# A change to a kernel

A Trainium2 kernel in raw Bass. Each change is traced through the code before it is run; then its result is given, and at the end why.

## The inputs

From the reference program:

~~~python
kernel_name = 'mk_adj_resnorm_d2_adj_r2_97d3ad'
~~~

The reference program's inputs, by name, type and shape:

~~~text
x: float32 [4096, 128]
adj: float32 [4096, 4096]
L0_gnn_W_proj: float32 [128, 128]
L0_gnn_b_proj: float32 [128]
L0_gnn_W_gcn: float32 [128, 128]
L0_gnn_b_gcn: float32 [128]
L1_gnn_node_weight: float32 [256, 128]
L1_gnn_node_bias: float32 [128]
L1_gnn_edge_weight: float32 [128, 128]
L1_gnn_edge_bias: float32 [128]
~~~

## The kernel

This version passes the check below. Parts that the changes do not touch are left out, as marked.

~~~python
import concourse.bass as bass
from concourse import mybir
from concourse.alu_op_type import AluOpType as ALU
from contextlib import ExitStack
import numpy as np
P = 128
SQ = 32
F = 128
TOP = 350
EPS = 1e-5
# ... lines 11 to 17 stand in the diff
    N = adj.shape[0]
    QUARTERS = P // SQ
    SPAN = N // 4
    BLOCKS = N // P
    CH = 512
    CHUNKS = N // CH
    ROWSETS = CH // SQ
    TILES = CH // P
    ALL_TILES = N // P
    PIECES = N // SPAN
    PCOLS = SPAN // QUARTERS
    HALVES = 2
    HB = PCOLS // HALVES // SQ
    PB = HB * HALVES
    SLOTS = 4
    HSLOTS = 4
    HPC = PIECES * HALVES
# ... lines 35 to 41 stand in the diff
    EARLY = 3
    ctx = ExitStack()
    with ctx:
        def sb(name, shape, dt=f32):
            return ctx.enter_context(nc.sbuf_tensor(name, shape, dt))
# ... lines 47 to 51 left out
        sb("shared", [P, HSLOTS * HB * CH])
        masks = nc.alloc_sbuf_tensor_at("masks", [P, HSLOTS, HB, CH], f32r, offset=shared_at)
        early = nc.alloc_sbuf_tensor_at("early", [P, 2, N], f32, offset=shared_at)
        a_rows = sb("a_rows", [P, SLOTS, ROWSETS, PCOLS])
        a_cols = sb("a_cols", [P, HSLOTS, HB, CH])
        x_rows = sb("x_rows", [P, BLOCKS, F])
        rhs = sb("rhs", [P, BLOCKS, F])
        x1_hi = sb("x1_hi", [P, BLOCKS, F], f32r)
        x1_lo = sb("x1_lo", [P, BLOCKS, F], f32r)
        z_t = sb("z_t", [P, CH])
        lent_at = -(-nc.sbuf_base // SQ) * SQ
        sb("lent", [P, CH + SQ])
        sm_t = nc.alloc_sbuf_tensor_at("sm_t", [P, CH], f32, offset=lent_at)
        b_row = nc.alloc_sbuf_tensor_at("b_row", [1, 3, F], f32, offset=lent_at)
        y_rows = sb("y_rows", [P, TILES, F])
        n_rows = sb("n_rows", [P, 2, TILES, F])
        w_pg = sb("w_pg", [P, 2, F])
        w_pne = sb("w_pne", [P, 3, F])
        b_col = sb("b_col", [P, 2])
        bias_bc = sb("bias_bc", [P, 2, F])
        diag = sb("diag", [P, BLOCKS])
# ... lines 73 to 82 stand in the diff
        over = sb("over", [P, CHUNKS])
        fails = sb("fails", [P, 2])
        flag = sb("flag", [1, 1], i32)
        top8 = sb("top8", [P, MAX8])
        held_at = sb("held_at", [P, 2])
        acc = [pb(f"acc{k}", [P, CH]) for k in range(2)]
        to_rows = pb("to_rows", [P, TILES, F])
# ... lines 90 to 95 stand in the diff
        last_rows = [to_rows[:, 0:PARTS[0][1], :],
                     to_cols[:, 0:PARTS[1][1] * F].rearrange("p (t f) -> p t f", f=F)]
        x_blocks = x.rearrange("(s q b j) f -> s q j b f", q=QUARTERS, b=PB, j=SQ)
        def quarter_of(s, q):
            return a_rows[SQ * q:SQ * (q + 1), s, :, :]
        def quarter_in(rows, s, q):
            span, half = rows
            src = adj[bass.ds(span * SPAN, SPAN), s * SPAN + q * PCOLS:s * SPAN + (q + 1) * PCOLS]
            return src.rearrange("(r h i) k -> h i r k", h=2, i=SQ)[half]
        def rows_out(rows, q):
            span, half = rows
            dst = out[bass.ds(span * SPAN + q * PCOLS, PCOLS), :]
            return dst.rearrange("(m h i) f -> h i m f", h=2, i=SQ)[half]
        def x_of(g, q):
            return x_rows[SQ * q:SQ * (q + 1), g * PB:(g + 1) * PB, :]
        def x_in(g, q):
            return x_blocks[g][q]
        def half_in(slot, h):
            w = PCOLS // HALVES
# ... lines 115 to 121 left out
        def group(t, g):
            return t[:, g * CH:(g + 1) * CH]
        def rows_at(t, rows):
            span, half = rows
            return t[:, bass.ds(span * PB, PB), :].rearrange("p (m h) f -> p m h f", h=2)[:, :, half, :]
        def diag_at(rows, m):
            span, half = rows
            return diag[:, bass.ds(span * PB + 2 * m + half, 1)]
        def by_set(t):
            return t.rearrange("f (q m i) -> f q m i", q=QUARTERS, i=SQ)
        def by_tile(t):
            return t.rearrange("f (m q i) -> f q m i", q=QUARTERS, i=SQ)
        def part_of(cols, at, tiles):
            return cols.rearrange("p (q m i) -> p q m i", q=QUARTERS, i=SQ)[:, :, at:at + tiles, :]\
# ... lines 136 to 141 left out
        g_small = row(3).rearrange("p (k f) -> p k f", f=F)
        g_pick, g_cols, g_gt, g_lt, g_sum, g_x, g_y = (g_small[:, k, :] for k in range(7))
        g_out = n_rows[:, 0, 0, :]
        g_pos = a_cols[:, 0:2, :, :].rearrange("p s b c -> p (s b c)").rearrange("p (b f) -> p b f", f=F)
        g_neg = a_cols[:, 2:4, :, :].rearrange("p s b c -> p (s b c)").rearrange("p (b f) -> p b f", f=F)
# ... lines 147 to 151 left out
        x_loaded = [sem(f"x_loaded{g}") for g in range(PIECES)]
        proj_loaded = sem("proj_loaded")
        gcn_loaded = sem("gcn_loaded")
        wl1_loaded = sem("wl1_loaded")
        a_loaded = [sem(f"a_loaded{k}") for k in range(SLOTS)]
# ... lines 157 to 161 left out
        bias_staged = sem("bias_staged")
        bias_ready = sem("bias_ready")
        turned = [sem("turned_l0"), sem("turned_l1")]
# ... lines 165 to 174 left out
        rows_ready = sem("rows_ready")
        last_summed = sem("last_summed")
        y_ready = sem("y_ready")
        y_step = sem("y_step")
        ln_step = sem("ln_step")
        normed = sem("normed")
        hi_ready = sem("hi_ready")
        lo_ready = sem("lo_ready")
        stored = [sem("stored0"), sem("stored1")]
# ... lines 184 to 205 left out
        def chunks(eng, body):
            body((0, 0, 0), None)
            with eng.Fori(0, (CHUNKS - 2) // 2) as pair:
                body((pair * 2 + 1, pair, 1), (pair * 2, pair, 0))
                body((pair * 2 + 2, pair + 1, 0), (pair * 2 + 1, pair, 1))
            body(LAST, (CHUNKS - 2, CHUNKS // 2 - 1, 0))
        def each_chunk(body):
            every = [(c, c // 2, c % 2) for c in range(CHUNKS - 1)] + [LAST]
            for before, chunk in zip([None] + every, every):
                body(chunk, before)
        def rows_of(layer, chunk):
            return (chunk[1] * -1 + (PIECES - 1), 1 - chunk[2]) if layer else (chunk[1], chunk[2])
        def next_of(chunk):
            c, span, parity = chunk
            return c + 1, span + parity, 1 - parity
        def is_first(c):
            return isinstance(c, int) and c == 0
        GROUPS = BLOCKS // TILES
        turns, hids, rhss = ([(kind, g) for g in range(GROUPS)] for kind in ("turn", "hid", "rhs"))
        USES = turns[:2]
        for k in range(GROUPS):
            USES += hids[k:k + 1] + rhss[max(k - 2, 0):max(k - 1, 0)] + turns[k + 2:k + 3]
        USES += rhss[GROUPS - 2:]
        by_dve = [k == "turn" or (k == "rhs" and g not in (1, 3)) for k, g in USES]
        HEAD = [stage[0][:], stage[1][:], stage[2][:], stage[3][:], to_cols[:],
                to_rows[:].rearrange("p t f -> p (t f)")]
        def bank_of(n):
            return HEAD[n % len(HEAD)]
        def count_of(kind, g):
            n = USES.index((kind, g))
# ... lines 236 to 241 left out
        def g_tiles(eng, body):
            with eng.Fori(0, PIECES) as span:
                with eng.Fori(0, QUARTERS) as q:
                    for e in range(PB // TILES):
# ... lines 246 to 252 left out
        SELECT_STEPS = 2 * ROUNDS + 5
        block = ctx.enter_context(nc.Block())
        @block.gpsimd
        def _(pool):
            nc.gpsimd.memset(ident[:], 0.0).then_inc(zeroed, 1)
            nc.gpsimd.memset(ones[:], 1.0).then_inc(consts, 1)
# ... lines 259 to 270 stand in the diff
                for q in SP_QUARTERS:
                    sp.dma_start(x_of(g, q), x_in(g, q)).then_inc(x_loaded[g], 16)
            def load_piece(rows, s):
                for q in SP_QUARTERS:
                    sp.dma_start(quarter_of(s, q), quarter_in(rows, s, q))\
                        .then_inc(a_loaded[s], 16)
            load_x(0)
            sp.dma_start(w_pg[:, 0, :], w_proj).then_inc(proj_loaded, 16)
            sp.dma_start(b_col[:, 0:1], b_proj.rearrange("(p a) -> p a", a=1)).then_inc(proj_loaded, 16)
            for g in range(1, PIECES):
# ... lines 281 to 286 stand in the diff
            sp.dma_start(w_pne[:, 2, :], edge_w).then_inc(wl1_loaded, 16)
            with nc.allow_non_contiguous_dma(reason="the diagonal"):
                for span in range(PIECES):
                    for q in range(QUARTERS):
                        at = (span * SPAN + q * PCOLS) * (N + 1)
# ... lines 292 to 305 stand in the diff
                sp.wait_ge(normed, CHUNKS + c + 1)
                for q in range(QUARTERS):
                    sp.dma_start(rows_out(rows, q),
                                 n_rows[SQ * q:SQ * (q + 1), parity, :, :]).then_inc(stored[parity], 16)
            def layer1(chunk, before):
                if chunk is LAST:
                    store(before)
                    return
                rows = rows_of(1, next_of(chunk))
                for s in range(PIECES):
                    sp.wait_ge(counted, PIECES * chunk[0] + s + 1)
                    load_piece(rows, s)
                if before:
                    store(before)
            each_chunk(layer1)
            for k, (at, tiles) in enumerate(PARTS):
                sp.wait_ge(normed, NORMS - len(PARTS) + k + 1)
                for q in range(QUARTERS):
                    sp.dma_start(rows_out(rows_of(1, LAST), q)[:, at:at + tiles, :],
                                 n_rows[SQ * q:SQ * (q + 1), LAST[2], at:at + tiles, :]).then_inc(stored[LAST[2]], 16)
            sp.wait_ge(stored[0], 16 * QUARTERS * (CHUNKS // 2))
            sp.wait_ge(stored[1], 16 * QUARTERS * (CHUNKS // 2 + 1))
            with when_failed(sp):
                def g_load0(t, at):
                    sp.wait_ge(g_tile_free, t + 1)
                    sp.dma_start(g_in, adj[bass.ds(t * P, P), :]).then_inc(g_loaded[0], 16)
                    sp.dma_start(g_x, x[bass.ds(t * P, P), :]).then_inc(g_loaded[0], 16)
                def g_load1(t, at):
                    sp.wait_ge(g_tile_free, t + ALL_TILES + 1)
                    sp.dma_start(g_in, adj[bass.ds(t * P, P), :]).then_inc(g_loaded[1], 16)
                    with nc.allow_non_contiguous_dma(reason="the diagonal"):
                        sp.dma_start(diag[:, 0:1], bass.AP(adj.tensor, t * (P * (N + 1)), [[N + 1, P], [1, 1]]))\
                            .then_inc(g_loaded[1], 16)
                    sp.wait_ge(normed, t + NORMS + ALL_TILES + 1)
                    sp.dma_start(out[bass.ds(t * P, P), :], g_out).then_inc(g_stored, 16)
                g_tiles(sp, g_load0)
                g_tiles(sp, g_load1)
                sp.wait_ge(g_stored, 16 * ALL_TILES)
        @block.scalar
        def _(act):
# ... lines 346 to 354 stand in the diff
            for g in range(1, PIECES):
                load_x(g)
            load_piece((0, 0), 0)
            act.wait_ge(consts, 2)
            nc.scalar.activation(signs[:, 0:1], ones[:, 0:1], ACT.Tanh)
            act.wait_ge(proj_loaded, 32)
            for n, (kind, g) in enumerate(USES):
                if by_dve[n]:
                    continue
                act.wait_ge(staged, n + 1)
# ... lines 365 to 372 stand in the diff
            act.wait_ge(gcn_loaded, 32)
            def relu_out(chunk):
                c, q, parity = chunk
                act.wait_ge(half_used[0], HPC * (c + 1))
                nc.scalar.activation(by_tile(z_t[:]), by_set(acc[parity][:]), ACT.Relu, bias=b_col[:, 1:2])\
                    .then_inc(z_ready, 1)
            def high_part(chunk):
                rows = rows_of(0, chunk)
                act.wait_ge(normed, chunk[0] + 1)
                nc.scalar.copy(rows_at(x1_hi, rows), rows_at(x_rows, rows)).then_inc(hi_ready, 1)
# ... lines 383 to 389 stand in the diff
                    act.wait_ge(turned[0], n + 1)
                    if h % HALVES == HALVES - 1 and chunk is not LAST:
# ... lines 392 to 411 stand in the diff
                    act.wait_ge(turned[1], c * HPC + HALVES * (s + 1))
                    nc.scalar.activation(piece, piece, ACT.Sign, accum_out=signs[:, bass.ds(col, 1)])\
                        .then_inc(signed, 1)
                    act.wait_ge(signed, col + 1)
                    nc.scalar.activation(piece, piece, ACT.Relu, scale=-1.0,
                                         accum_out=negs[:, bass.ds(col, 1)]).then_inc(counted, 1)
                    if chunk is not LAST:
                        act.wait_ge(counted, col + 1)
                        load_piece(rows_of(1, next_of(chunk)), s)
            def keep_sums(chunk):
# ... lines 422 to 428 stand in the diff
                               last_acc[part][:, 0:tiles * P].rearrange("f (q m i) -> f q m i", q=QUARTERS, i=SQ))\
                    .then_inc(sums_kept, 1)
            with when_failed(act):
                def g_layer0(t, at):
# ... lines 433 to 436 left out
        def _(dve):
            def turn(layer, c, h):
                s, hs = h // HALVES, h % HSLOTS
                n = c * HPC + h
                if h % HALVES == 0 and not (layer == 1 and is_first(c)):
                    dve.wait_ge(a_loaded[s], 16 * QUARTERS * (c + layer * (CHUNKS - 1) + 1))
                if h >= HSLOTS or not is_first(c):
                    dve.wait_ge(half_used[layer], n + 1 - HSLOTS)
                elif layer == 1:
                    dve.wait_ge(half_used[0], HPC * CHUNKS + n + 1 - HSLOTS)
                nc.vector.transpose(half_out(hs), half_in(s, h % HALVES)).then_inc(turned[layer], 1)
                return n, hs
            for n, (kind, g) in enumerate(USES):
                if not by_dve[n]:
                    continue
                if kind == "rhs" and g in (4, 5, 7):
                    turn(0, 0, (4, 5, 7).index(g))
                dve.wait_ge(staged, n + 1)
                if kind == "turn":
                    nc.vector.tensor_copy(group(feat_t, g), bank_of(n)).then_inc(stage_dve, 1)
# ... lines 457 to 563 stand in the diff
                nc.vector.tensor_copy(by_tile(sm_t[:])[:, :, at:at + tiles, :],
                                      last_acc_m[part][:, 0:tiles * P]
                                      .rearrange("f (q m i) -> f q m i", q=QUARTERS, i=SQ)).then_inc(sums_m_kept, 1)
            def last_norm(part):
                at, tiles = PARTS[part]
                y = y_rows[:, at:at + tiles, :]
                dve.wait_ge(rows_ready, 2 * CHUNKS + part)
                dve.wait_ge(y_step, CHUNKS)
                nc.vector.tensor_tensor(y, y, last_rows[part], ALU.add).then_inc(y_ready, 1)
                dve.wait_ge(y_ready, 2 * CHUNKS + part)
# ... lines 574 to 594 stand in the diff
                                 axis=mybir.AxisListType.X).then_inc(stats_step, 1)
            dve.wait_ge(stats_step, 1)
            nc.vector.reduce_sum(fails[:, 1:2], negs[:], axis=mybir.AxisListType.X).then_inc(stats_step, 1)
            dve.wait_ge(stats_pe, 1)
            nc.vector.tensor_scalar(over[0:SQ, :], stats_at[0:SQ, 0:CHUNKS], float(TOP), None, ALU.is_gt)\
# ... lines 600 to 606 stand in the diff
                .then_inc(stats_step, 1)
            dve.wait_ge(stats_step, 5)
            nc.vector.tensor_scalar(flag[:], over[0:1, 0:1], 0.0, None, ALU.is_gt).then_inc(stats_step, 1)
            last_norm(0)
            last_sums_m(1)
            last_norm(1)
            dve.wait_ge(normed, NORMS)
            dve.wait_ge(stats_step, 6)
            nc.vector.memset(held_at[:], 0.0).then_inc(flag_ready, 1)
            with when_failed(dve):
                def held(signal, value):
# ... lines 618 to 620 left out
                def keep_largest(t):
                    base = t * SELECT_STEPS
                    dve.wait_ge(g_loaded[0], t * 32 + 32)
                    nc.vector.scalar_tensor_tensor(out=g_work, in0=g_in, scalar=0.0, in1=g_in, op0=ALU.max,
                                                   op1=ALU.mult).then_inc(g_squared, 1)
                    dve.wait_ge(g_tanh, t + 1)
                    nc.vector.tensor_copy(g_work, g_kept).then_inc(g_select, 1)
                    with dve.Fori(0, ROUNDS) as r:
                        held(g_select, base + r * 2 + 1)
                        nc.vector.max(top8[:], g_work).then_inc(g_select, 1)
                        held(g_select, base + r * 2 + 2)
                        nc.vector.match_replace(out=g_work, in_to_replace=top8[:], in_values=g_work,
                                                imm_value=0.0).then_inc(g_select, 1)
                    done = base + 2 * ROUNDS
                    held(g_select, done + 1)
                    nc.vector.max(top8[:], g_work).then_inc(g_select, 1)
                    held(g_select, done + 2)
                    nc.vector.memset(top8[:, REST:MAX8], 0.0).then_inc(g_select, 1)
                    held(g_select, done + 3)
# ... lines 640 to 642 left out
                    nc.vector.tensor_tensor(g_kept, g_kept, g_work, ALU.subtract).then_inc(g_select, 1)
                    held(g_select, done + 5)
                def g_contract(layer, u):
                    rows = g_blk(g_kept if layer == 0 else g_in)
                    nc.vector.memset(g_sum, 0.0).then_inc(g_added, 1)
                    with dve.Fori(0, PIECES) as s, dve.Fori(0, PB) as k:
                        n = u * BLOCKS + s * PB + k
                        nc.vector.tensor_copy(g_pick.rearrange("p (q j) -> p q j", j=SQ),
                                              rows[:, bass.ds(s, 1), bass.ds(k, 1), :, :]
# ... lines 652 to 654 left out
                        last = nc.vector.tensor_copy(g_cols, stage[0][:, 0:P])
                        if layer == 1:
                            nc.vector.tensor_scalar(g_gt, stage[0][:, 0:P], 0.0, None, ALU.is_gt)
                            last = nc.vector.tensor_scalar(g_lt, stage[0][:, 0:P], 0.0, None, ALU.is_lt)
                        last.then_inc(g_split, 1)
                        dve.wait_ge(g_product, n + 1)
                        dve.wait_ge(g_added, n + u + 1)
# ... lines 662 to 668 stand in the diff
                    g_contract(0, t)
                    nc.vector.tensor_tensor(g_y, g_sum, bias_bc[:, 1, :], ALU.add).then_inc(g_y_step, 1)
                    dve.wait_ge(g_y_step, t * 2 + 1)
                    nc.vector.scalar_tensor_tensor(out=g_y, in0=g_y, scalar=0.0, in1=g_x, op0=ALU.max,
                                                   op1=ALU.add).then_inc(g_y_step, 1)
# ... lines 674 to 676 left out
                    nc.vector.tensor_copy(g_nodes(*at), to_cols[:, 0:P].rearrange("f (b j) -> f b j", j=SQ))\
                        .then_inc(g_x1_kept, 1)
                    held(g_x1_kept, t + 1)
                    nc.vector.memset(held_at[:, 1:2], 0.0).then_inc(g_tile_free, 1)
                g_tiles(dve, g_layer0)
                with dve.Fori(0, BLOCKS) as b:
                    nc.vector.tensor_copy(g_pick, feat_t[:, bass.ds(b * P, P)]).then_inc(g_w_picked, 1)
                    dve.wait_ge(g_w_product, b + 1)
                    for k, kept in enumerate((g_pos, g_neg, rhs)):
                        last = nc.vector.tensor_copy(kept[:, b, :], stage[0][:, k * F:(k + 1) * F])
                    last.then_inc(g_w_kept, 1)
                dve.wait_ge(g_w_kept, BLOCKS)
                def g_layer1(t, at):
                    dve.wait_ge(g_loaded[1], t * 32 + 32)
                    g_contract(1, t + ALL_TILES)
                    nc.vector.tensor_copy(g_pick.rearrange("f (b j) -> f b j", j=SQ), g_nodes(*at))\
                        .then_inc(g_x1_picked, 1)
                    dve.wait_ge(g_x1_turned, t + 1)
                    nc.vector.tensor_tensor(g_y, g_sum, to_cols[:, 0:P], ALU.add).then_inc(g_y_step, 1)
                    dve.wait_ge(g_y_step, (t + ALL_TILES) * 2 + 1)
                    nc.vector.scalar_tensor_tensor(out=g_y, in0=bias_bc[:, 0, :], scalar=diag[:, 0:1],
                                                   in1=g_y, op0=ALU.mult, op1=ALU.add).then_inc(g_y_step, 1)
                    dve.wait_ge(g_y_step, (t + ALL_TILES) * 2 + 2)
                    g_norm(t + ALL_TILES)
                    held(g_stored, t * 16 + 16)
# ... lines 702 to 704 left out
        def _(pe):
            pe.wait_ge(consts, 2)
            for n, (kind, g) in enumerate(USES):
# ... lines 708 to 710 left out
                if kind == "turn":
                    pe.wait_ge(x_loaded[g * TILES // PB], 16 * QUARTERS)
                    for k in range(TILES):
                        last = nc.tensor.transpose(bank[:, k * P:(k + 1) * P], x_rows[:, g * TILES + k, :], ident[:])
                elif kind == "hid":
# ... lines 716 to 719 left out
                else:
# ... lines 721 to 723 left out
                    for k in range(TILES):
                        last = nc.tensor.matmul(bank[:, k * P:(k + 1) * P], blk(h_t, g * TILES + k),
                                                w_pg[:, 1, :], start=True, stop=True)
                last.then_inc(staged, 1)
            def turn_to_rows(chunk):
# ... lines 729 to 735 stand in the diff
            def layer0(chunk, before):
                c, q, parity = chunk
                if not isinstance(c, int) or c > 1:
                    pe.wait_ge(z_ready, c - 1)
                for h in range(HPC):
# ... lines 741 to 752 stand in the diff
                        last = nc.tensor.matmul(acc[parity][:], rhs[:, b, :], a_cols[:, h % HSLOTS, k, :],
                                                start=(b == 0), stop=(b == BLOCKS - 1))
                    last.then_inc(half_used[0], 1)
                    if h == 0 and before:
                        turn_to_rows(before)
            chunks(pe, layer0)
            def products(sums, sums_m, b, cols, mask):
                nc.tensor.matmul(sums, x_rows[:, b, :], cols, start=(b == 0), stop=(b == BLOCKS - 1))
                nc.tensor.matmul(sums_m, x1_hi[:, b, :], mask, start=(b == 0), stop=False)
                return nc.tensor.matmul(sums_m, x1_lo[:, b, :], mask, start=False, stop=(b == BLOCKS - 1))
            def block_products(parity, h, k):
                return products(acc[parity][:], acc_m[parity][:], h * HB + k, a_cols[:, h % HSLOTS, k, :],
                                masks[:, h % HSLOTS, k, :])
            def weigh(rows, at, tiles):
                for k in range(tiles):
                    nc.tensor.matmul(rows[:, k, :], blk(z_t, at + k), w_pne[:, 2, :], start=True, stop=False)
                    last = nc.tensor.matmul(rows[:, k, :], blk(sm_t, at + k), w_pne[:, 0, :], start=False, stop=True)
                last.then_inc(rows_ready, 1)
            def chunk_rows(chunk):
# ... lines 772 to 777 stand in the diff
                for h in range(HPC):
                    if h == 0:
                        pe.wait_ge(lo_ready, CHUNKS - 1)
                    if h == HPC - HALVES:
                        pe.wait_ge(lo_ready, CHUNKS)
                    pe.wait_ge(masked, h + 1)
                    for k in range(HB):
                        last = block_products(0, h, k)
# ... lines 786 to 791 stand in the diff
                    last_chunk(before)
                    return
                if not before:
                    first_chunk()
                    return
                if not isinstance(c, int) or c > 1:
                    pe.wait_ge(sums_kept, c - 1)
                    pe.wait_ge(sums_m_kept, c - 1)
                for h in range(HPC):
                    pe.wait_ge(masked, c * HPC + h + 1)
                    for k in range(HB):
                        last = block_products(parity, h, k)
# ... lines 804 to 806 left out
            def last_chunk(before):
                apart = HPC - TOGETHER
                def half_products(h, part):
                    at, tiles = PARTS[part]
                    for k in range(HB):
                        last = products(last_acc[part][:, 0:tiles * P], last_acc_m[part][:, 0:tiles * P], h * HB + k,
                                        part_of(a_cols[:, h % HSLOTS, k, :], at, tiles),
                                        part_of(masks[:, h % HSLOTS, k, :], at, tiles))
                    return last
                def part_rows(part):
                    at, tiles = PARTS[part]
                    pe.wait_ge(sums_kept, CHUNKS + part)
                    pe.wait_ge(sums_m_kept, CHUNKS + part)
                    if part == 0:
                        pe.wait_ge(y_ready, 2 * CHUNKS - 1)
                    weigh(last_rows[part], at, tiles)
                pe.wait_ge(sums_kept, LAST[0] - 1)
                pe.wait_ge(sums_m_kept, LAST[0] - 1)
                for h in range(apart):
                    pe.wait_ge(masked, LAST[0] * HPC + h + 1)
# ... lines 827 to 830 left out
                for h in range(apart, HPC):
                    pe.wait_ge(masked, LAST[0] * HPC + h + 1)
# ... lines 833 to 835 left out
                for q in range(QUARTERS):
                    last = nc.tensor.matmul(stats_at[0:SQ, 0:CHUNKS], ident[:, q * SQ:(q + 1) * SQ], chunk_signs[:],
                                            start=(q == 0), stop=(q == QUARTERS - 1))
# ... lines 839 to 849 left out
            with when_failed(pe):
                def g_contract(layer, u):
                    with pe.Fori(0, BLOCKS) as b:
                        n = u * BLOCKS + b
                        pe.wait_ge(g_picked, n + 1)
                        nc.tensor.transpose(stage[0][:, 0:P], g_pick, ident[:]).then_inc(g_turned, 1)
# ... lines 856 to 861 left out
                def g_layer0(t, at):
                    g_contract(0, t)
                    pe.wait_ge(normed, t + NORMS + 1)
                    nc.tensor.transpose(to_cols[:, 0:P], g_out, ident[:]).then_inc(g_row_turned, 1)
# ... lines 866 to 870 left out
                def g_layer1(t, at):
                    g_contract(1, t + ALL_TILES)
                    pe.wait_ge(g_x1_picked, t + 1)
                    nc.tensor.transpose(to_cols[:, 0:P], g_pick, ident[:]).then_inc(g_x1_turned, 1)
# ... lines 875 to 891 left out
~~~

## The check

Each version is built for the chip and then run in the instruction-level simulator with its race detector on. The run must end, and the outputs must be finite and agree with the reference within bounds. A version can fail by a data race, a semaphore race, a deadlock, NaN or inf, wrong values, a read of memory that it has not written, or a refusal by the build. The simulator fills memory that was never written with NaN and refuses most reads of bytes that still belong to an earlier tile.

## Change 1, to the kernel above

~~~diff
--- before.py
+++ after.py
@@ -11,7 +11,7 @@
 MAX8 = 8
 RSQRT_SEED = 0x5F3759DF
 NEWTON = 3
-LN_STEPS = 5 + 3 * NEWTON
+LN_STEPS = 4 + 3 * NEWTON
 def build(nc, x, adj, w_proj, b_proj, w_gcn, b_gcn, node_w, node_b, edge_w, edge_b, out):
     f32, f32r, i32 = mybir.dt.float32, mybir.dt.float32r, mybir.dt.int32
     ACT = mybir.ActivationFunctionType
@@ -35,7 +35,7 @@
     SP_QUARTERS = range(QUARTERS // 2)
     ACT_QUARTERS = range(QUARTERS // 2, QUARTERS)
     LAST = (CHUNKS - 1, CHUNKS // 2 - 1, 1)
-    SQ_POOL = HB * CH * 5 // 8
+    SQ_POOL = HB * CH * 3 // 4
     PARTS = [(0, TILES // 2), (TILES // 2, TILES // 2)]
     TOGETHER = 3
     NORMS = 2 * CHUNKS + 1
@@ -73,10 +73,10 @@
         ident = sb("ident", [P, P])
         ones = sb("ones", [P, P])
         bn = sb("bn", [P, TILES, 6])
-        mean = sb("mean", [P, TILES])
+        mean_var = sb("mean_var", [P, TILES, 2])
         var = sb("var", [P, TILES])
-        root = sb("root", [P, TILES])
-        tmp = sb("tmp", [P, TILES])
+        rstd = sb("rstd", [P, TILES])
+        root_sb = sb("root_sb", [P, 2, TILES])
         signs = sb("signs", [P, CHUNKS * PIECES])
         negs = sb("negs", [P, CHUNKS * PIECES])
         chunk_signs = sb("chunk_signs", [P, CHUNKS])
@@ -90,6 +90,7 @@
         to_cols = pb("to_cols", [P, CH])
         stage = [pb(f"stage{k}", [P, CH]) for k in range(4)]
         acc_m = stage[2:4]
+        root_ps = to_cols[:, CH - 2 * TILES:CH].rearrange("p (k t) -> p k t", t=TILES)
         last_acc = [acc[LAST[2]], stage[0]]
         last_acc_m = [acc_m[LAST[2]], stage[1]]
         stats_at = acc[1 - LAST[2]]
@@ -259,12 +260,20 @@
             pool.wait_ge(zeroed, 1)
             nc.gpsimd.affine_select(out=ident[:], in_=ident[:], compare_op=ALU.not_equal, fill=1.0, base=0,
                                     pattern=[[-1, P]], channel_multiplier=1).then_inc(consts, 1)
+            def low_part(chunk):
+                rows = rows_of(0, chunk)
+                pool.wait_ge(hi_ready, chunk[0] + 1)
+                nc.gpsimd.tensor_tensor(rows_at(x1_lo, rows), rows_at(x_rows, rows), rows_at(x1_hi, rows).bitcast(f32),
+                                        ALU.subtract).then_inc(lo_ready, 1)
             def layer0(chunk, before):
                 for h in range(HPC):
                     part = flat(a_cols, h % HSLOTS)[:, 0:SQ_POOL]
                     pool.wait_ge(turned[0], chunk[0] * HPC + h + 1)
                     nc.gpsimd.tensor_tensor(part, part, part, ALU.mult).then_inc(squared_pool, 1)
-            chunks(pool, layer0)
+                if before:
+                    low_part(before)
+            each_chunk(layer0)
+            low_part(LAST)
         @block.sync
         def _(sp):
             def load_x(g):
@@ -281,6 +290,14 @@
                 load_x(g)
             for s in range(PIECES):
                 load_piece((0, 0), s)
+            def layer0(chunk, before):
+                if chunk is LAST:
+                    return
+                rows = rows_of(0, next_of(chunk))
+                for s in range(PIECES):
+                    sp.wait_ge(turned[0], HPC * chunk[0] + HALVES * (s + 1))
+                    load_piece(rows, s)
+            each_chunk(layer0)
             for k, b in enumerate((node_b, edge_b, b_gcn)):
                 sp.dma_start(b_row[:, k, :], b.rearrange("(a f) -> a f", a=1)).then_inc(wl1_loaded, 16)
             sp.dma_start(w_pne[:, 0:2, :], node_w.rearrange("(s p) f -> p s f", p=P)).then_inc(wl1_loaded, 16)
@@ -292,14 +309,6 @@
                         sp.dma_start(diag[SQ * q:SQ * (q + 1), span * PB:(span + 1) * PB],
                                      bass.AP(adj.tensor, at, [[N + 1, SQ], [SQ * (N + 1), PB]]))\
                             .then_inc(wl1_loaded, 16)
-            def layer0(chunk, before):
-                if chunk is LAST:
-                    return
-                rows = rows_of(0, next_of(chunk))
-                for s in range(PIECES):
-                    sp.wait_ge(turned[0], HPC * chunk[0] + HALVES * (s + 1))
-                    load_piece(rows, s)
-            each_chunk(layer0)
             def store(chunk):
                 c, _, parity = chunk
                 rows = rows_of(1, chunk)
@@ -346,9 +355,11 @@
             def load_x(g):
                 for q in ACT_QUARTERS:
                     act.dma_start(x_of(g, q), x_in(g, q)).then_inc(x_loaded[g], 16)
+            def load_quarter(rows, s, q):
+                act.dma_start(quarter_of(s, q), quarter_in(rows, s, q)).then_inc(a_loaded[s], 16)
             def load_piece(rows, s):
                 for q in ACT_QUARTERS:
-                    act.dma_start(quarter_of(s, q), quarter_in(rows, s, q)).then_inc(a_loaded[s], 16)
+                    load_quarter(rows, s, q)
             load_x(0)
             act.dma_start(w_pg[:, 1, :], w_gcn).then_inc(gcn_loaded, 16)
             act.dma_start(b_col[:, 1:2], b_gcn.rearrange("(p a) -> p a", a=1)).then_inc(gcn_loaded, 16)
@@ -365,8 +376,8 @@
                 if kind == "hid":
                     nc.scalar.activation(group(h_t, g), bank_of(n), ACT.Tanh, bias=b_col[:, 0:1])\
                         .then_inc(stage_act, 1)
-                    if g in (1, 3, 6):
-                        load_piece((0, 0), 1 + (1, 3, 6).index(g))
+                    if 0 < g < GROUPS - 1:
+                        load_quarter((0, 0), (g + 1) // 2, ACT_QUARTERS[(g + 1) % 2])
                 else:
                     nc.scalar.copy(rhs[:, g * TILES:(g + 1) * TILES, :],
                                    bank_of(n).rearrange("p (b f) -> p b f", f=F)).then_inc(stage_act, 1)
@@ -383,7 +394,7 @@
             def layer0(chunk, before):
                 c = chunk[0]
                 for h in range(HPC):
-                    if h == 3 and before:
+                    if h == 2 and before:
                         relu_out(before)
                     n = c * HPC + h
                     hs = h % HSLOTS
@@ -392,20 +403,20 @@
                         load_piece(rows_of(0, next_of(chunk)), h // HALVES)
                     rest = flat(a_cols, hs)[:, SQ_POOL:]
                     nc.scalar.activation(rest, rest, ACT.Square).then_inc(squared_act, 1)
-                    if h == HPC - 1 and before:
+                    if h == 7 and before:
                         high_part(before)
                     act.wait_ge(squared_act, n + 1)
                     act.wait_ge(squared_pool, n + 1)
                     nc.scalar.activation(a_cols[:, hs, :, :], a_cols[:, hs, :, :], ACT.Tanh)\
                         .then_inc(tanh_done, 1)
-            chunks(act, layer0)
+            each_chunk(layer0)
             relu_out(LAST)
             def layer1(chunk, before):
                 c = chunk[0]
                 for s in range(PIECES):
-                    if s == 1 and before:
+                    if s == 0 and before:
                         keep_sums(before)
-                    if s == 0 and not before:
+                    if s == 1 and not before:
                         high_part(LAST)
                     piece = a_rows[:, s, :, :]
                     col = c * PIECES + s
@@ -422,7 +433,7 @@
                 c, q, parity = chunk
                 act.wait_ge(half_used[1], HPC * (c + 1))
                 nc.scalar.copy(by_tile(z_t[:]), by_set(acc[parity][:])).then_inc(sums_kept, 1)
-            chunks(act, layer1)
+            each_chunk(layer1)
             for part, (at, tiles) in enumerate(PARTS):
                 act.wait_ge(last_summed, part + 1)
                 nc.scalar.copy(by_tile(z_t[:])[:, :, at:at + tiles, :],
@@ -457,107 +468,78 @@
                 else:
                     nc.vector.tensor_copy(rhs[:, g * TILES:(g + 1) * TILES, :],
                                           bank_of(n).rearrange("p (b f) -> p b f", f=F)).then_inc(stage_dve, 1)
-            def norm(base, src, dst, tiles):
-                v, y, t, m = var[:, 0:tiles], root[:, 0:tiles], tmp[:, 0:tiles], mean[:, 0:tiles]
-                even, odd = bn[:, 0:tiles, 0:3], bn[:, 0:tiles, 3:6]
-                def step(k, ins):
-                    ins.then_inc(ln_step, 1)
-                    dve.wait_ge(ln_step, base + k)
-                def variance():
+            def norm(base, src, dst, tiles, scratch, waited):
+                y, t = scratch[:, 0, 0:tiles], scratch[:, 1, 0:tiles]
+                v, r = var[:, 0:tiles], rstd[:, 0:tiles]
+                def stats():
                     for k in range(tiles):
                         ins = nc.vector.bn_stats(bn[:, k, :], src(k))
-                    step(1, ins)
-                    nc.vector.tensor_tensor(t, even[:, :, 1], odd[:, :, 1], ALU.subtract)
-                    nc.vector.tensor_tensor(m, even[:, :, 1], odd[:, :, 1], ALU.add)
-                    step(2, nc.vector.tensor_tensor(v, even[:, :, 2], odd[:, :, 2], ALU.add))
-                    nc.vector.tensor_scalar(m, m, 0.5, None, ALU.mult)
-                    nc.vector.tensor_scalar(v, v, 1.0 / F, EPS, ALU.mult, ALU.add)
-                    step(3, nc.vector.scalar_tensor_tensor(out=t, in0=t, scalar=0.25, in1=t, op0=ALU.mult,
-                                                           op1=ALU.mult))
-                    step(4, nc.vector.tensor_tensor(v, v, t, ALU.add))
-                    step(5, nc.vector.tensor_scalar(y.bitcast(i32), v.bitcast(i32), -0.5, float(RSQRT_SEED),
-                                                    ALU.mult, ALU.add))
-                def newton():
+                    ins.then_inc(ln_step, 1)
+                def root():
+                    waited(ln_step, base + 1)
+                    for k in range(tiles):
+                        ins = nc.vector.bn_aggr(mean_var[:, k, :], bn[:, k, :])
+                    ins.then_inc(ln_step, 1)
+                    waited(ln_step, base + 2)
+                    nc.vector.tensor_scalar(v, mean_var[:, 0:tiles, 1], EPS, None, ALU.add).then_inc(ln_step, 1)
+                    waited(ln_step, base + 3)
+                    nc.vector.tensor_scalar(y.bitcast(i32), v.bitcast(i32), -0.5, float(RSQRT_SEED), ALU.mult, ALU.add)\
+                        .then_inc(ln_step, 1)
                     for n in range(NEWTON):
-                        k = 6 + 3 * n
-                        step(k, nc.vector.scalar_tensor_tensor(out=t, in0=y, scalar=-0.5, in1=y, op0=ALU.mult,
-                                                               op1=ALU.mult))
-                        step(k + 1, nc.vector.tensor_tensor(t, t, v, ALU.mult))
-                        step(k + 2, nc.vector.scalar_tensor_tensor(out=y, in0=t, scalar=1.5, in1=y, op0=ALU.add,
-                                                                   op1=ALU.mult))
+                        k = base + 4 + 3 * n
+                        waited(ln_step, k)
+                        nc.vector.scalar_tensor_tensor(out=t, in0=y, scalar=-0.5, in1=y, op0=ALU.mult, op1=ALU.mult)\
+                            .then_inc(ln_step, 1)
+                        waited(ln_step, k + 1)
+                        nc.vector.tensor_tensor(t, t, v, ALU.mult).then_inc(ln_step, 1)
+                        waited(ln_step, k + 2)
+                        nc.vector.scalar_tensor_tensor(out=y if n < NEWTON - 1 else r, in0=t, scalar=1.5, in1=y,
+                                                       op0=ALU.add, op1=ALU.mult).then_inc(ln_step, 1)
                 def scaled():
+                    waited(ln_step, base + LN_STEPS)
                     for k in range(tiles):
-                        ins = nc.vector.tensor_scalar(dst(k), src(k), mean[:, k:k + 1], root[:, k:k + 1],
+                        ins = nc.vector.tensor_scalar(dst(k), src(k), mean_var[:, k, 0:1], rstd[:, k:k + 1],
                                                       ALU.subtract, ALU.mult)
                     ins.then_inc(normed, 1)
-                return variance, newton, scaled
-            def residual0(chunk):
-                c = chunk[0]
-                dve.wait_ge(rows_ready, c + 1)
-                nc.vector.tensor_tensor(y_rows[:], to_rows[:], rows_at(x_rows, rows_of(0, chunk)), ALU.add).then_inc(y_ready, 1)
-                dve.wait_ge(y_ready, c + 1)
+                return stats, root, scaled
             def norm0(chunk, part):
                 c = chunk[0]
-                kept = rows_at(x_rows, rows_of(0, chunk))
-                norm(LN_STEPS * c, lambda k: y_rows[:, k, :], lambda k: kept[:, k, :], TILES)[part]()
-            def low_part(chunk):
-                rows = rows_of(0, chunk)
-                dve.wait_ge(hi_ready, chunk[0] + 1)
-                nc.vector.tensor_tensor(rows_at(x1_lo, rows), rows_at(x_rows, rows), rows_at(x1_hi, rows).bitcast(f32),
-                                        ALU.subtract).then_inc(lo_ready, 1)
+                rows = rows_at(x_rows, rows_of(0, chunk))
+                if part == 0:
+                    dve.wait_ge(rows_ready, c + 1)
+                    nc.vector.tensor_tensor(to_rows[:], to_rows[:], rows, ALU.add).then_inc(y_ready, 1)
+                    dve.wait_ge(y_ready, c + 1)
+                norm(LN_STEPS * c, lambda k: to_rows[:, k, :], lambda k: rows[:, k, :], TILES, root_ps,
+                     dve.wait_ge)[part]()
             def layer0(chunk, before):
                 for h in range(0 if before else EARLY, HPC):
                     turn(0, chunk[0], h)
-                    if h == 4 and before:
-                        residual0(before)
-                        norm0(before, 0)
-                    if h == 5 and before:
-                        norm0(before, 1)
-                    if h == 6 and before:
-                        norm0(before, 2)
-                    if h == 7 and before:
-                        low_part(before)
-                    if chunk is LAST and h == 4:
-                        dve.wait_ge(bias_staged, 1)
-                        nc.vector.tensor_copy(bias_bc[:], stage[0][:, 0:2 * F].rearrange("p (k f) -> p k f", f=F))\
-                            .then_inc(bias_ready, 1)
-            chunks(dve, layer0)
-            def before_layer1(h):
-                if h == 3:
-                    residual0(LAST)
-                    norm0(LAST, 0)
-                    norm0(LAST, 1)
-                    norm0(LAST, 2)
-                if h == 4:
-                    low_part(LAST)
+                    if h in (4, 5, 6) and before:
+                        norm0(before, h - 4)
+            each_chunk(layer0)
             def keep_sums_m(chunk):
                 c, _, parity = chunk
                 dve.wait_ge(half_used[1], HPC * (c + 1))
                 nc.vector.tensor_copy(by_tile(sm_t[:]), by_set(acc_m[parity][:])).then_inc(sums_m_kept, 1)
-            def norm1(chunk, part):
-                c, q, parity = chunk
+            def biases(chunk):
+                c = chunk[0]
                 rows = rows_of(1, chunk)
-                if part == 0:
-                    dve.wait_ge(rows_ready, CHUNKS + c + 1)
-                    for k in range(TILES):
-                        ins = nc.vector.scalar_tensor_tensor(out=y_rows[:, k, :], in0=bias_bc[:, 0, :],
-                                                             scalar=diag_at(rows, k),
-                                                             in1=to_rows[:, k, :], op0=ALU.mult, op1=ALU.add)
-                    ins.then_inc(y_step, 1)
-                    dve.wait_ge(y_step, c + 1)
-                    nc.vector.tensor_tensor(y_rows[:], y_rows[:], rows_at(x_rows, rows), ALU.add).then_inc(y_ready, 1)
-                    dve.wait_ge(y_ready, CHUNKS + c + 1)
-                if part == 2 and (not isinstance(c, int) or c > 1):
-                    dve.wait_ge(stored[parity], q * (16 * QUARTERS))
-                norm(LN_STEPS * (CHUNKS + c), lambda k: y_rows[:, k, :], lambda k: n_rows[:, parity, k, :],
-                     TILES)[part]()
-            def last_biases():
-                rows = rows_of(1, LAST)
                 for k in range(TILES):
                     ins = nc.vector.scalar_tensor_tensor(out=y_rows[:, k, :], in0=bias_bc[:, 0, :],
                                                          scalar=diag_at(rows, k),
                                                          in1=rows_at(x_rows, rows)[:, k, :], op0=ALU.mult, op1=ALU.add)
                 ins.then_inc(y_step, 1)
+            def norm1(chunk, part):
+                c, q, parity = chunk
+                if part == 0:
+                    dve.wait_ge(rows_ready, CHUNKS + c + 1)
+                    dve.wait_ge(y_step, c + 1)
+                    nc.vector.tensor_tensor(y_rows[:], y_rows[:], to_rows[:], ALU.add).then_inc(y_ready, 1)
+                    dve.wait_ge(y_ready, CHUNKS + c + 1)
+                if part == 2 and c > 1:
+                    dve.wait_ge(stored[parity], q * (16 * QUARTERS))
+                norm(LN_STEPS * (CHUNKS + c), lambda k: y_rows[:, k, :], lambda k: n_rows[:, parity, k, :], TILES,
+                     root_sb, dve.wait_ge)[part]()
             def last_sums_m(part):
                 at, tiles = PARTS[part]
                 dve.wait_ge(last_summed, part + 1)
@@ -574,21 +556,29 @@
                 if part == 0:
                     dve.wait_ge(stored[LAST[2]], 16 * QUARTERS * LAST[1])
                 for step in norm(LN_STEPS * (2 * CHUNKS - 1 + part), lambda k: y[:, k, :],
-                                 lambda k: n_rows[:, LAST[2], at + k, :], tiles):
+                                 lambda k: n_rows[:, LAST[2], at + k, :], tiles, root_sb, dve.wait_ge):
                     step()
             def layer1(chunk, before):
                 for h in range(HPC):
-                    if not before:
-                        before_layer1(h)
                     if h == 3 and before:
                         keep_sums_m(before)
                     n, hs = turn(1, chunk[0], h)
                     dve.wait_ge(turned[1], n + 1)
                     nc.vector.tensor_scalar(masks[:, hs, :, :], a_cols[:, hs, :, :], 0.0, None, ALU.is_gt)\
                         .then_inc(masked, 1)
-                    if h >= 5 and before:
+                    if not before:
+                        if h in (3, 4, 5):
+                            norm0(LAST, h - 3)
+                        if h == 7:
+                            dve.wait_ge(bias_staged, 1)
+                            nc.vector.tensor_copy(bias_bc[:], stage[0][:, 0:2 * F].rearrange("p (k f) -> p k f", f=F))\
+                                .then_inc(bias_ready, 1)
+                            dve.wait_ge(bias_ready, 1)
+                    elif h == 4:
+                        biases(before)
+                    elif h in (5, 6, 7):
                         norm1(before, h - 5)
-            chunks(dve, layer1)
+            each_chunk(layer1)
             dve.wait_ge(counted, CHUNKS * PIECES)
             nc.vector.memset(fails[:], 0.0)
             nc.vector.reduce_sum(chunk_signs[:], signs[:].rearrange("p (c s) -> p c s", s=PIECES),
@@ -600,7 +590,7 @@
                 .then_inc(stats_step, 1)
             dve.wait_ge(stats_step, 3)
             nc.vector.reduce_sum(fails[0:SQ, 0:1], over[0:SQ, :], axis=mybir.AxisListType.X).then_inc(stats_step, 1)
-            last_biases()
+            biases(LAST)
             last_sums_m(0)
             dve.wait_ge(stats_pe, 2)
             nc.vector.reduce_sum(over[0:1, 0:1], stats_at[0:1, CHUNKS:CHUNKS + 2], axis=mybir.AxisListType.X)\
@@ -662,7 +652,8 @@
                         nc.vector.tensor_tensor(g_sum, g_sum, stage[1][:, 0:F], ALU.add).then_inc(g_added, 1)
                     dve.wait_ge(g_added, (u + 1) * (BLOCKS + 1))
                 def g_norm(u):
-                    for part in norm((u + NORMS) * LN_STEPS, lambda k: g_y, lambda k: g_out, 1):
+                    for part in norm((u + NORMS) * LN_STEPS, lambda k: g_y, lambda k: g_out, 1, root_sb,
+                                     held):
                         part()
                 def g_layer0(t, at):
                     keep_largest(t)
@@ -729,7 +720,7 @@
                 c = chunk[0]
                 pe.wait_ge(z_ready, c + 1)
                 if not is_first(c):
-                    pe.wait_ge(y_ready, c)
+                    pe.wait_ge(normed, c)
                 for k in range(TILES):
                     last = nc.tensor.transpose(to_rows[:, k, :], z_t[:, k * P:(k + 1) * P], ident[:])
                 last.then_inc(rows_ready, 1)
@@ -741,12 +732,6 @@
                     n = c * HPC + h
                     if not before:
                         emptied(pe, USES.index(("rhs", h)))
-                    if chunk is LAST and h == 0:
-                        pe.wait_ge(wl1_loaded, 16 * (5 + PIECES * QUARTERS))
-                        nc.tensor.matmul(stage[0][:, 0:F], ones[0:1, :], b_row[:, 0, :], start=True, stop=False)
-                        nc.tensor.matmul(stage[0][:, 0:F], ones[0:1, :], b_row[:, 1, :], start=False, stop=True)
-                        nc.tensor.matmul(stage[0][:, F:2 * F], ones[0:1, :], b_row[:, 2, :], start=True, stop=True)\
-                            .then_inc(bias_staged, 1)
                     pe.wait_ge(tanh_done, n + 1)
                     for k in range(HB):
                         b = h * HB + k
@@ -772,6 +757,7 @@
                 c = chunk[0]
                 pe.wait_ge(sums_kept, c + 1)
                 pe.wait_ge(sums_m_kept, c + 1)
+                pe.wait_ge(normed, CHUNKS)
                 pe.wait_ge(y_ready, CHUNKS + c)
                 weigh(to_rows, 0, TILES)
             def first_chunk():
@@ -786,6 +772,12 @@
                         if h == 0 and k == 0:
                             turn_to_rows(LAST)
                     last.then_inc(half_used[1], 1)
+                    if h == 1:
+                        pe.wait_ge(wl1_loaded, 16 * (5 + PIECES * QUARTERS))
+                        nc.tensor.matmul(stage[0][:, 0:F], ones[0:1, :], b_row[:, 0, :], start=True, stop=False)
+                        nc.tensor.matmul(stage[0][:, 0:F], ones[0:1, :], b_row[:, 1, :], start=False, stop=True)
+                        nc.tensor.matmul(stage[0][:, F:2 * F], ones[0:1, :], b_row[:, 2, :], start=True, stop=True)\
+                            .then_inc(bias_staged, 1)
             def layer1(chunk, before):
                 c, q, parity = chunk
                 if chunk is LAST:
~~~

### Trace

1. Hunks in order.
   - LN_STEPS goes from 14 to 13, and SQ_POOL from 5/8 to 3/4.
   - `mean`, `root`, `tmp` become `mean_var`, `rstd`, `root_sb`. `root_ps` is a view of the last 8 columns of `to_cols`.
   - Pool takes over `low_part`.
   - SP moves the layer 0 piece loads ahead of the bias, weight and diagonal loads.
   - ACT loads single quarters in the head. `relu_out`, `keep_sums` and `high_part` shift.
   - ACT, DVE and Pool loops become unrolled `each_chunk`.
   - DVE `norm` is rewritten with a scratch argument. `norm0` works in `to_rows`, `biases` fills `y_rows`, and the bias copy moves to layer 1.
   - PE waits on `normed` where it waited on `y_ready`. The bias matmuls move into `first_chunk`.

2. Sizes. `rows_of` gives spans 0..PIECES-1 = 0..3 over CHUNKS/2 pairs, so CHUNKS = 8 and N = 4096. Then SPAN = 1024, PCOLS = 256, HB = 4, PB = 8, HPC = 8, TILES = 4, GROUPS = 8. `h == 7` equals the old `HPC - 1`. The scratch tensors go from 16 to 24 floats per partition, a 32-byte growth.

3. Does LN_STEPS match the increments? `stats` gives 1, `bn_aggr` 2, `v` 3, the seed 4, and three Newton rounds take 5 to 13. `scaled` waits for `base + 13`. The counts agree, including the bases for layer 1 and the last parts.

4. Are the head loads complete? `(g + 1) // 2` for g = 1..6 gives pieces 1,1,2,2,3,3, and `(g + 1) % 2` alternates ACT's two quarters. Piece 0 is loaded by `load_piece`. Each `a_loaded[s]` still receives 64 from SP and ACT together.

5. Layer 0 cycle, chunk 1. ACT runs `relu_out` of chunk 0 at h = 2, waiting `half_used[0] >= 8`. PE reaches 8 from tanh counts already issued. PE runs `turn_to_rows` after its h = 0, needing `z_ready >= 1`. DVE's turn at h = 4 needs from PE only the h = 0 increment, and `norm0` part 0 then waits `rows_ready >= 1`. `normed` reaches 1 at h = 6; ACT's `high_part` at h = 7 waits for it; Pool's `low_part` follows its eight squares. No wait points backward.

6. Does PE overwrite `to_rows` too soon, since it now holds the residual? `pe.wait_ge(normed, c)` follows `scaled`, whose last instruction increments after earlier DVE instructions on a FIFO queue. In layer 1, `pe.wait_ge(normed, CHUNKS)` protects the final layer 0 residual, and `y_ready, CHUNKS + c` protects later chunks. That closes.

7. Layer 1, chunk 0. PE h = 0 needs `lo_ready >= 7`, supplied by Pool after chunk 7's squares. PE then turns LAST; DVE runs `norm0(LAST, ...)` at h = 3, 4, 5. Turns at h = 4, 5 need `half_used[1]` 1 and 2, given by PE before h = 6. `normed` 8 releases ACT's `high_part(LAST)` at s = 1, Pool's `low_part(LAST)` gives `lo_ready` 8, and PE h = 6 proceeds. There is no cycle.

8. Bias data. SP's `wl1_loaded` total is 3 + 1 + 1 + 16 = 21 transfers, which is PE's 5 + 16. PE writes `stage[0]` after h = 1; DVE waits `bias_staged`, copies, and waits `bias_ready`. `b_row` shares bytes with `sm_t`, but the first `keep_sums_m` waits for `half_used[1] >= 8`, later than the bias matmuls. `biases` reads `diag` only after that chain.

9. `x_rows` read by `biases(before)` at chunk 1, h = 4: the writer is `norm0(LAST, 2)`. `keep_sums_m` at h = 3 waits `half_used[1] >= 8`, which passes through `lo_ready`, `hi_ready` and `normed` 8. The read is ordered. `y_step` reaches 8 with LAST; `y_ready` is 8 + 7 before the two last parts, as `last_norm` expects.

10. Pool operands in `low_part` are `x1_lo`, `x_rows`, `x1_hi`, all SBUF, so the Trainium skill's PSUM page rule that GpSimd cannot touch PSUM is kept. ACT's `keep_sums` at s = 0 waits for PE's previous chunk, whose masks DVE has no need of ACT's current chunk to finish.

11. Is `root_ps` free? Columns 504..511 of `to_cols` were last staged in the head, where the sixth-bank rotation puts `to_cols` last at n = 22, `rhs` group 6, copied out by DVE itself. The next PE use is part 1 of the last chunk. Bank sharing with another engine does not arise during `norm0`. `y` is seeded before it is read, and writes are 4-byte.

12. Are the Newton operands legal with that scratch? `norm0` passes `root_ps`, so `y` and `t` lie in PSUM. The step `scalar_tensor_tensor(out=t, in0=y, scalar=-0.5, in1=y, ...)` has both tensor inputs in PSUM, and so has `in0=t, scalar=1.5, in1=y`. The Trainium skill, on PSUM, states that a VectorE instruction may take at most one tensor input from PSUM and that the second of two is read as zeros. The inputs of `scalar_tensor_tensor` are tensors, not pointer scalars, so the exception does not apply. `tensor_tensor(t, t, v)` has one PSUM input and is fine. In the kernel before, `root` and `tmp` were SBUF, so this operand pair is new.

13. Effect if it were executed by that rule: t = -0.5·y·0 = 0, then y = 1.5·0 = 0, so `rstd` = 0 and every layer 0 normed row becomes 0. That is finite and wrong. If the operand rule is enforced while building, the kernel is refused before any run. The rule page describes silence on the chip, and the printed lines do not show whether the builder checks it.

14. Weighing. The counts, loads, bank reuse and wait cycles close. The one fault is the pair of PSUM tensor inputs in `norm0`'s Newton rounds, on every schedule. An operand check in the build would meet it first; without one, the result would be zeros in `x_rows` if the simulator follows the rule, or a pass if it does not model it. The forecast is a refusal by the build, with notable doubt because the enforcement is not visible.

Verdict before the run: the build refuses it (chance of passing: 40 in 100).

### Result

The version was refused by the build.

~~~text
AssertionError: scalar_tensor_tensor: in0 and in1 cannot both be in PSUM; an instruction reads at most one non-scalar input from PSUM (copy one to SBUF first)
  line 216, in each_chunk: body(chunk, before)
  line 518, in layer0: norm0(before, h - 4)
  line 512, in norm0: norm(LN_STEPS * c, lambda k: to_rows[:, k, :], lambda k: rows[:, k, :], TILES, root_ps,
  line 491, in root: nc.vector.scalar_tensor_tensor(out=t, in0=y, scalar=-0.5, in1=y, op0=ALU.mult, op1=ALU.mult)\
~~~

## Trying a fix

Step 12 found it: the refused `scalar_tensor_tensor` takes `y` from `root_ps` as `in0` and `in1`. The same repair must cure the round's last step, with `t` and `y` both there. Putting only `y` in `root_sb` cures both and leaves `t` in PSUM.

~~~diff
--- before.py
+++ after.py
@@ -470,5 +470,5 @@
                                           bank_of(n).rearrange("p (b f) -> p b f", f=F)).then_inc(stage_dve, 1)
             def norm(base, src, dst, tiles, scratch, waited):
-                y, t = scratch[:, 0, 0:tiles], scratch[:, 1, 0:tiles]
+                y, t = root_sb[:, 0, 0:tiles], scratch[:, 1, 0:tiles]
                 v, r = var[:, 0:tiles], rstd[:, 0:tiles]
                 def stats():
~~~

Each Newton instruction now reads at most one tensor from PSUM: `y` twice from SBUF, then `t` with `v`, then `t` with `y`. `root_sb` is already allocated, so no space or count changes, and only DVE uses it, behind the same `ln_step` waits. What remains is a second fault that the early refusal hid, in the unrolled loops, the moved bias copy or the left-out lines; the printed waits close, so a pass is likelier. Chance of passing: 77 in 100.

The patched version passed the check.

The run confirms that the patched version builds and gives correct outputs; it was not run on a chip. The patch cures the operand fault and adds no wait. It gives up part of the change, since `y` no longer lies in `root_ps` during layer 0, while `t` does. Passing `root_sb` instead of `root_ps` in `norm0` would be another place to mend, but would take both out of PSUM.

## Why change 1 failed

The deciding rule is that one VectorE instruction reads at most one non-scalar input from PSUM. The refusal enforces it, and the Trainium skill's PSUM page states the same limit for tensor inputs. Before the change, the Newton operands `root`, `tmp` and `var` were all allocated with `sb`, so that storage kept these lines legal whichever of them an instruction named twice.

On a chip. The build refuses this version, so no program exists and nothing reaches a chip.

The trace in hindsight. The forecast of a refusal was right. Step 12 decided it, by tracing `root_ps` into both inputs of the Newton instruction; step 11 had checked that storage for reuse, bank sharing, seeding and write width, not for how many inputs of one instruction read it. The doubt in steps 13 and 14, whether the build enforces the operand limit, is settled by the message. The zero `rstd` worked out in step 13 was not run. The patched version keeps `t` in PSUM and all 13 increments per norm, and its pass agrees with the count in step 3.

To carry over. When a change moves a VectorE scratch operand from SBUF to PSUM, recheck every instruction that takes it as a tensor input, above all one that names the same tile as both `in0` and `in1`, and count its PSUM inputs.
